# Filler matmuls on the tensor engine between real work in both stages, with the scalar engine's key-comparison copies moved later in the round

A Trainium2 kernel in raw Bass, reviewed for correctness before it was run.

## The reference

~~~python
import numpy as np
import jax
import jax.numpy as jnp
def _softmax(x, axis=-1):
    return jax.nn.softmax(x, axis=axis)
def _gelu(x):
    return jax.nn.gelu(x, approximate=True)
def _silu(x):
    return jax.nn.silu(x)
def _sigmoid(x):
    return jax.nn.sigmoid(x)
def _layernorm(x, axis=-1, eps=1e-05):
    m = jnp.mean(x, axis=axis, keepdims=True)
    v = jnp.var(x, axis=axis, keepdims=True)
    return (x - m) / jnp.sqrt(v + eps)
def _scatter_add(tgt, idx, src, axis=0):
    return tgt.at[idx].add(src)
def _segment_sum(src, seg, n):
    return jax.ops.segment_sum(src, seg, n)
kernel_name = 'mk_gnn_preln_d2_gnn_r64_6a6c5a'
def setup_inputs(seed: int=0):
    np.random.seed(seed)
    _w = jnp.asarray
    def _rec_inputs():
        import jax
        import jax.numpy as jnp
        _gk = jax.random.key(seed)
        x = -0.0007083 + 1.001 * jax.random.normal(jax.random.fold_in(_gk, 1), (100000, 48), jnp.float32)
        src = jax.random.randint(jax.random.fold_in(_gk, 2), (25000,), 0, 100000, jnp.int32)
        dst = jnp.minimum((100000 * jax.random.uniform(jax.random.fold_in(_gk, 3), (25000,)) ** 2.0).astype(jnp.int32), 99999)
        _o = jnp.argsort(dst, stable=True)
        src = src[_o]
        dst = dst[_o]
        edge_attr_40 = jax.random.uniform(jax.random.fold_in(_gk, 13), (25000, 40), jnp.float32, 0.0, 1)
        edge_type_8 = jax.random.randint(jax.random.fold_in(_gk, 15), (25000,), 0, 8, jnp.int32)
        edge_weight = jax.random.uniform(jax.random.fold_in(_gk, 16), (25000,), jnp.float32, 0.0, 6.99999)
        edge_weight1 = jax.random.uniform(jax.random.fold_in(_gk, 17), (25000, 1), jnp.float32, 0.0, 1)
        node_type_119 = jax.random.randint(jax.random.fold_in(_gk, 18), (100000,), 0, 119, jnp.int32)
        node_vec = jax.random.uniform(jax.random.fold_in(_gk, 19), (100000,), jnp.float32, 0.0, 1.49999)
        return (x, src, dst, edge_attr_40, edge_type_8, edge_weight, edge_weight1, node_type_119, node_vec)
    x, src, dst, edge_attr_40, edge_type_8, edge_weight, edge_weight1, node_type_119, node_vec = _rec_inputs()
    def _L0_gnn_setup():
        import jax, jax.numpy as jnp
        import numpy as np
        CUTOFF = 6.0
        LN_EPS = 1e-05
        key = jax.random.key(seed)
        ks = jax.random.split(key, 16)
        N, E, H, R, NEL, G = (50000, 12500, 48, 40, 119, 32)
        inp = {'h': jax.random.normal(ks[0], (N, H), jnp.float32), 'edge_index': jax.random.randint(ks[1], (2, E), 0, N, jnp.int64), 'edge_attr': jax.random.uniform(ks[2], (E, R), jnp.float32), 'distances': jax.random.uniform(ks[3], (E,), jnp.float32) * 7.0, 'atom_z': jax.random.randint(ks[4], (N,), 0, NEL, jnp.int64), 'node_mult': jax.random.uniform(ks[5], (N,), jnp.float32) + 0.5, 'batch': jnp.zeros((N,), jnp.int64), 'W1': jax.random.normal(ks[6], (H, R), jnp.float32) / np.sqrt(R), 'b1': jax.random.normal(ks[7], (H,), jnp.float32) * 0.01, 'W2': jax.random.normal(ks[8], (H, H), jnp.float32) / np.sqrt(H), 'b2': jax.random.normal(ks[9], (H,), jnp.float32) * 0.01, 'emb': jax.random.normal(ks[10], (NEL, G), jnp.float32) * 0.01, 'adaptW': jax.random.normal(ks[11], (G, G), jnp.float32) * 0.01, 'gamma': jnp.ones((H,), jnp.float32), 'beta': jnp.zeros((H,), jnp.float32)}
        return inp
    _L0_gnn_all = _L0_gnn_setup()
    _L0_gnn_in = {k: v for k, v in _L0_gnn_all.items() if k in ('W1', 'b1', 'W2', 'b2', 'emb', 'adaptW', 'gamma', 'beta')}
    del _L0_gnn_all
    def _L1_gnn_setup():
        import jax, jax.numpy as jnp
        import numpy as np
        N_NODES = 50000
        N_EDGES = 25000
        IN_FEAT = 48
        OUT_FEAT = 48
        NUM_RELS = 8
        key = jax.random.key(seed)
        ks = jax.random.split(key, 9)
        s1 = float(np.sqrt(2.0) * np.sqrt(6.0 / (IN_FEAT + IN_FEAT)))
        s2 = float(np.sqrt(2.0) * np.sqrt(6.0 / (IN_FEAT + OUT_FEAT)))
        return {'inputs': jax.random.normal(ks[0], (N_NODES, IN_FEAT), dtype=jnp.float32), 'norm': jax.random.uniform(ks[1], (N_EDGES, 1), dtype=jnp.float32), 'weight1': jax.random.uniform(ks[2], (NUM_RELS, IN_FEAT, IN_FEAT), jnp.float32, -s1, s1), 'weight2': jax.random.uniform(ks[3], (NUM_RELS, IN_FEAT, OUT_FEAT), jnp.float32, -s2, s2), 'bias1': jax.random.normal(ks[4], (IN_FEAT,), dtype=jnp.float32) * 0.1, 'bias2': jax.random.normal(ks[5], (OUT_FEAT,), dtype=jnp.float32) * 0.1, 'src': jax.random.randint(ks[6], (N_EDGES,), 0, N_NODES, dtype=jnp.int64) if jax.config.jax_enable_x64 else jax.random.randint(ks[6], (N_EDGES,), 0, N_NODES).astype(jnp.int32), 'dst': jax.random.randint(ks[7], (N_EDGES,), 0, N_NODES).astype(jnp.int32), 'rel_type': jax.random.randint(ks[8], (N_EDGES,), 0, NUM_RELS).astype(jnp.int32)}
    _L1_gnn_all = _L1_gnn_setup()
    _L1_gnn_in = {k: v for k, v in _L1_gnn_all.items() if k in ('weight1', 'weight2', 'bias1', 'bias2')}
    del _L1_gnn_all
    return {'x': x, 'src': src, 'dst': dst, 'edge_attr_40': edge_attr_40, 'edge_type_8': edge_type_8, 'edge_weight': edge_weight, 'edge_weight1': edge_weight1, 'node_type_119': node_type_119, 'node_vec': node_vec, 'L0_gnn_W1': _L0_gnn_in['W1'], 'L0_gnn_b1': _L0_gnn_in['b1'], 'L0_gnn_W2': _L0_gnn_in['W2'], 'L0_gnn_b2': _L0_gnn_in['b2'], 'L0_gnn_emb': _L0_gnn_in['emb'], 'L0_gnn_adaptW': _L0_gnn_in['adaptW'], 'L0_gnn_gamma': _L0_gnn_in['gamma'], 'L0_gnn_beta': _L0_gnn_in['beta'], 'L1_gnn_weight1': _L1_gnn_in['weight1'], 'L1_gnn_weight2': _L1_gnn_in['weight2'], 'L1_gnn_bias1': _L1_gnn_in['bias1'], 'L1_gnn_bias2': _L1_gnn_in['bias2']}
def reference(x, src, dst, edge_attr_40, edge_type_8, edge_weight, edge_weight1, node_type_119, node_vec, L0_gnn_W1, L0_gnn_b1, L0_gnn_W2, L0_gnn_b2, L0_gnn_emb, L0_gnn_adaptW, L0_gnn_gamma, L0_gnn_beta, L1_gnn_weight1, L1_gnn_weight2, L1_gnn_bias1, L1_gnn_bias2):
    import jax
    import jax.numpy as jnp
    def _L0_gnn_ref(h, edge_index, edge_attr, distances, atom_z, node_mult, batch, W1, b1, W2, b2, emb, adaptW, gamma, beta):
        import jax, jax.numpy as jnp
        import numpy as np
        CUTOFF = 6.0
        LN_EPS = 1e-05
        src, dst = (edge_index[0], edge_index[1])
        N = h.shape[0]
        gate = jax.nn.silu(edge_attr @ W1.T + b1) @ W2.T + b2
        ei = emb[atom_z[src]]
        ej = emb[atom_z[dst]]
        adapt_logit = jnp.sum(ei * (ej @ adaptW.T), axis=-1, keepdims=True)
        gate = gate + adapt_logit
        cw = jnp.where(distances < CUTOFF, 0.5 * (jnp.cos(jnp.pi * distances / CUTOFF) + 1.0), 0.0)
        mj = node_mult[dst]
        msg = gate * h[dst] * (cw * mj)[:, None]
        agg = jax.ops.segment_sum(msg, src, num_segments=N)
        tot = jax.ops.segment_sum(mj, src, num_segments=N)
        agg = agg / jnp.clip(tot, 1e-08, None)[:, None]
        x = h + agg
        mu = jnp.mean(x, axis=-1, keepdims=True)
        var = jnp.mean(jnp.square(x - mu), axis=-1, keepdims=True)
        return (x - mu) / jnp.sqrt(var + LN_EPS) * gamma + beta
    def _L1_gnn_ref(inputs, norm, weight1, weight2, bias1, bias2, src, dst, rel_type):
        import jax, jax.numpy as jnp
        import numpy as np
        N_NODES = 50000
        N_EDGES = 25000
        IN_FEAT = 48
        OUT_FEAT = 48
        NUM_RELS = 8
        h1 = jax.nn.relu(jnp.einsum('ni,rij->nrj', inputs, weight1) + bias1)
        h2 = jnp.einsum('nrj,rjo->nro', h1, weight2)
        msg = h2[src, rel_type] * norm
        agg = jax.ops.segment_sum(msg, dst, num_segments=inputs.shape[0])
        return jax.nn.relu(agg + bias2)
    edge_index = jnp.stack([src, dst])
    batch0 = jnp.zeros((100000,), jnp.int32)
    h = jnp.maximum(_layernorm(x, axis=-1), 0.0)
    x = x + _L0_gnn_ref(h, edge_index, edge_attr_40, edge_weight, node_type_119, node_vec, batch0, L0_gnn_W1, L0_gnn_b1, L0_gnn_W2, L0_gnn_b2, L0_gnn_emb, L0_gnn_adaptW, L0_gnn_gamma, L0_gnn_beta)
    h = jnp.maximum(_layernorm(x, axis=-1), 0.0)
    x = x + _L1_gnn_ref(h, edge_weight1, L1_gnn_weight1, L1_gnn_weight2, L1_gnn_bias1, L1_gnn_bias2, src, dst, edge_type_8)
    return x
_drawn_inputs = setup_inputs
def setup_inputs(seed=0):
    import zlib
    import numpy as np
    out = dict(_drawn_inputs(seed))
    spreads = {'L0_gnn_gamma': (1.0, 0.2), 'L0_gnn_beta': (0.0, 0.1)}
    factors = {'node_vec': 64.0,
     'L0_gnn_b1': 56.771,
     'L0_gnn_b2': 38.141,
     'L0_gnn_emb': 64.0,
     'L0_gnn_adaptW': 64.0,
     'L1_gnn_bias1': 5.931}
    for name, (base, spread) in spreads.items():
        noise = np.random.default_rng([zlib.crc32(name.encode()), seed]).standard_normal(out[name].shape)
        drawn = base * np.exp(spread * noise) if base else spread * noise
        out[name] = jnp.asarray(drawn.astype(out[name].dtype))
    for name, factor in factors.items():
        out[name] = (out[name] * factor).astype(out[name].dtype)
    return out
~~~

## The kernel before

This version passed the check below.

Parts that the change does not touch are left out, as marked.

~~~python
from contextlib import ExitStack
import concourse.bass as bass
from concourse import mybir
import numpy as np
F32 = mybir.dt.float32
I32 = mybir.dt.int32
BF16 = mybir.dt.bfloat16
ALU = mybir.AluOpType
ACT = mybir.ActivationFunctionType
AX_X = mybir.AxisListType.X
P = 128
N = 100000
E = 25000
H = 48
RAD = 40
NREL = 8
NTYPE = 119
GEMB = 32
CUTOFF = 6.0
EPS = 1e-5
TILES = 4
BE = TILES * P
NBLOCK = -(-E // BE)
COLS = NBLOCK * TILES
NR = 16
NP = NBLOCK * P * NR
NT = NP + TILES * P
NULL = N
assert NULL < NP
TW = H + 2
AW = H + 1
XW = 2 * AW
G = TILES + NR
LO = 2 * P
NHI = NP // LO
assert NHI * LO == NP
CW1 = NREL * H
KC = CW1 // P
OFF = -1.0e30
HALF = 64
PC = NR * H
HR = NR // 2
KEPT = PC + 2 * G
AHEAD = 34
ARRIVE = 8
LAG = 18
LAG1 = 4
AHEAD1 = 6
FIRST = 4
BEHIND = 2
STEPS = 14
PRERUN = FIRST + 2 * STEPS
T2S = 3
SKEW = 4
ROUNDS = NBLOCK + SKEW
assert SKEW % 2 == 0 and SKEW > T2S
FILLS = 14
RUN = 788
assert NT * XW % (FILLS * RUN) == 0
SLOTS = 4
RES = 38
POOL_SET = 16
CONSTS = 13
GROUP = 4
NBITS = 32
assert GROUP * NBITS == P
GROUPS = -(-NBLOCK // GROUP)
APART = -2.0 * NBITS
def place(t):
    return sum(P * (u + 1) for u in range(t))
WIN = place(TILES)
def build(nc, table, both, xt_in_dram, xn_in_dram, types, edge_src, edge_dst, src_rows, dst_rows, edge_feat, dist, norm, rel,
          w1t, b1, w2b, embt, adaptt, gamma, beta, rw1, rb1, rw2, rb2, out):
    agg0 = nc.dram_tensor("agg0", [2 * NT, AW], F32).ap()
    agg1 = nc.dram_tensor("agg1", [NT, H], F32).ap()
    kept = nc.dram_tensor("kept", [NBLOCK, P, KEPT], F32).ap()
    x_mid = nc.dram_tensor("x_mid", [NBLOCK, P, PC], F32).ap()
    low = nc.dram_tensor("low", [NBLOCK, BE], BF16).ap()
# ... lines 79 to 84 left out
    with ExitStack() as ctx:
        def sb(name, shape, dt=F32):
            return ctx.enter_context(nc.sbuf_tensor(name, shape, dt))
        def sem(name):
            return ctx.enter_context(nc.semaphore(name))
# ... lines 90 to 93 left out
        ident = sb("ident", [P, P])
        ident_bf = sb("ident_bf", [P, P], BF16)
        later = sb("later", [P, P], BF16)
        bit_of = sb("bit_of", [P, 1], I32)
# ... lines 98 to 111 left out
        rows = pair_of(sb, "rows", [P, BE], I32)
        same = pair_of(sb, "same", [P, WIN])
        t2 = ring_of(sb, T2S, "t2", [P, G, XW])
        kept_in = ring_of(sb, T2S, "kept_in", [P, TILES * H + KEPT])
# ... lines 116 to 138 left out
        msg1_t = sb("msg1_t", [P, BE // 2])
        msg1 = sb("msg1", [P, TILES, H])
        ahead1 = sb("ahead1", [P, TILES])
        turned1 = sb("turned1", [P, TILES])
# ... lines 143 to 152 left out
        with ExitStack() as stage_one:
            def sb1(name, shape, dt=F32):
                return stage_one.enter_context(nc.sbuf_tensor(name, shape, dt))
# ... lines 156 to 206 left out
            msum = sb1("msum", [P, TILES])
            msg = pair_of(sb1, "msg", [P, TILES, AW])
        x_res = sb("x_res", [P, RES * NR + TILES, H])
        def x_rows(b):
            if b < NBLOCK - RES:
                return x2[b % 2][:, :, :]
            at = (NBLOCK - 1 - b) * NR
            return x_res[:, at:at + G, :]
        halves = hid1[:, :, :, :].rearrange("p k h n -> p (k h n)")
        agg_last = [y[:, 0:NR, :].rearrange("p r h -> p (r h)"), ysq[:, 0:NR, :].rearrange("p r h -> p (r h)"),
                    halves[:, 0:PC], halves[:, PC:2 * PC]]
        x_last = [w[:, 0:PC] for w in (kept_in[0], kept_in[1], kept_in[2], t2[2][:, :, :].rearrange("p r w -> p (r w)"))]
        sums_in = ([(w[:, :, :].rearrange("p r h -> p (r h)"), 4) for w in (y, ysq, x2[0], x2[1])]
                   + [(hid1[:, :, :, :].rearrange("p k h n -> p (k h n)"), 7)])
        sums = [w[:, k * TILES * AW:(k + 1) * TILES * AW].rearrange("p (t w) -> p t w", w=AW)
                for w, fit in sums_in for k in range(fit)][0:LAG]
        x_beta = [v[:, 0:NR, :] for v in x2]
        out_sb = [t2[k // 2][:, :, :].rearrange("p r w -> p (r w)")[:, k % 2 * PC:(k % 2 + 1) * PC] for k in range(SLOTS)]
        def psum(name, shape):
            return ctx.enter_context(nc.psum_tensor(name, shape, F32))
        ps_t = psum("ps_t", [P, 512])
        ps_m = psum("ps_m", [P, 512])
        ps_qs = psum("ps_qs", [P, 2, 512])
        ps_q, ps_s = ps_qs[:, 0, :], ps_qs[:, 1, :]
        ps_flat = ps_qs[:, :, :].rearrange("p a n -> p (a n)")
        v = ps_flat[:, 0:G * H].rearrange("p (r h) -> p r h", h=H)
        ktot = ps_flat[:, G * H:G * H + G]
        yrstd = ps_flat[:, G * H + G:G * H + 2 * G]
        ps_sums1 = ps_m[:, BE // 2:BE // 2 + TILES * H]
        ps_k = pair_of(psum, "ps_k", [P, 2, 512])
        ps_c = ps_k[0]
        ps_l = [ps_k[1][:, a, 0:NHI] for a in range(2)]
        ps_h1 = ps_m[0:H, :]
        ps_dots = [ps_k[1][:, 0, 0:P], ps_k[1][:, 0, P:3 * P], ps_k[1][:, 1, 0:3 * P], ps_k[1][:, 0, 0:BE]]
        ps_gate = ps_s[:, BE // 2:BE // 2 + TILES * H]
        keys_in = pair_of(sem, "keys_in")
        nodes_in = ring_of(sem, ARRIVE, "nodes_in")
        rows_in = pair_of(sem, "rows_in")
        feat_in = pair_of(sem, "feat_in")
        lows_in = pair_of(sem, "lows_in")
        xt_in = pair_of(sem, "xt_in")
        xn_in = pair_of(sem, "xn_in")
        kept_stored = pair_of(sem, "kept_stored")
        chunk_in = ring_of(sem, T2S, "chunk_in")
        ends_in = ring_of(sem, T2S, "ends_in")
        kept_got = ring_of(sem, T2S, "kept_got")
        x_stored = pair_of(sem, "x_stored")
        last_in = ring_of(sem, SLOTS, "last_in")
        out_stored = ring_of(sem, SLOTS, "out_stored")
        names = ("idx_in consts_in types_in_done src_in_done rw1_in rb1_in wide_set agg1_set low_stored added0 added1 "
                 "pool_set vec_set act_set pe_set keys_set low_set "
                 "low_hot_done low_done zsel_done onehot_done turned_t_done onehot_t_done q_done logit_done "
                 "xsum_done ec_done ecsq_done var_e_done var_d_done std_done c_done rl_done sqd_done "
                 "dsum_done dc_done rsum_done pc_done same_done turned_done once_done coef_done rstd_done coef_r_done hdst_done "
                 "h1_done gate_in_done gate_done glog_done raw_done msum_done msg_done weight_done sums_done "
                 "sums_copied "
                 "asum_done ac_done asq_done arl_done avar_done arsum_done astd_done apc_done "
                 "tot_done rtot_done ktot_done u_done y_done ysq_done yssq_done yvar_done ystd_done yrstd_done ynrm_done "
                 "ygam_done x2_done x2b_done stat_done cen_done sq_done evar_done estd_done erstd_done rel_done "
                 "h2_done h2t_done h2t_copied k0_done k1_done k2_done relu0_done relu1_done relu2_done m1_done m1_copied "
                 "m1t_done msg1_done bits_done signs_done dots_done same1_done turned1_done once1_done sums1_done sums1_copied "
                 "x_beta_done out_done").split()
        S = {n: sem(n) for n in names}
        def need(eng, semaphore, value):
            if value > 0:
# ... lines 272 to 280 left out
        def _(sp):
            def bc(a, n):
                return a.rearrange("(o n) -> o n", o=1).to_broadcast([P, n])
            def load_feat(b):
                need(sp, S["h1_done"], b - 1)
                sp.dma_start(feat[b % 2][:, :], edge_feat[b]).then_inc(feat_in[b % 2], 16)
            def load_rows(b):
                need(sp, S["same_done"], b - 1)
                sp.dma_start(rows[b % 2][:, :], src_rows[b:b + 1, :].to_broadcast([P, BE])).then_inc(rows_in[b % 2], 16)
            def load_lows(b):
                need(sp, S["low_hot_done"], b - 1)
                sp.dma_start(lows[b % 2][:, :], low[b:b + 1, :].to_broadcast([P, BE])).then_inc(lows_in[b % 2], 16)
            def load_xt(c):
                need(sp, S["c_done"], c - 1)
# ... lines 295 to 362 left out
            def load_keys(k):
                need(sp, S["signs_done"], k - 1)
                for q in range(GROUP):
                    b = min(k * GROUP + q, NBLOCK - 1)
                    sp.dma_start(rows[k % 2][q * NBITS:(q + 1) * NBITS, :],
                                 dst_rows[b:b + 1, :].to_broadcast([NBITS, BE])).then_inc(keys_in[k % 2], 16)
            load_keys(0)
            load_keys(1)
            for i in range(SKEW, SKEW + T2S):
                load_wide(i)
            for i in range(ROUNDS):
                if i % GROUP == 2 and 2 <= i // GROUP + 2 < GROUPS:
                    load_keys(i // GROUP + 2)
                sp.wait_ge(S["x2_done"], i + 1)
# ... lines 377 to 400 left out
        def _(pool):
# ... lines 402 to 418 left out
            nc.gpsimd.iota(iota_lo[:, :], pattern=[[P, 2]], base=0, channel_multiplier=1,
                           allow_small_or_imprecise_dtypes=True).then_inc(S["pool_set"], 1)
            nc.gpsimd.iota(bit_of[:, :], pattern=[[0, 1]], base=0, channel_multiplier=1).then_inc(S["pool_set"], 1)
            pool.wait_ge(S["idx_in"], 32)
            gather(0)
            nc.gpsimd.iota(iota_hi[:, :], pattern=[[1, NHI]], base=0, channel_multiplier=0,
                           allow_small_or_imprecise_dtypes=True).then_inc(S["pool_set"], 1)
            nc.gpsimd.iota(iota_type[:, :], pattern=[[1, NTYPE]], base=0, channel_multiplier=0,
                           allow_small_or_imprecise_dtypes=True).then_inc(S["pool_set"], 1)
            nc.gpsimd.iota(iota_rel[:, :], pattern=[[1, NREL]], base=0, channel_multiplier=0,
                           allow_small_or_imprecise_dtypes=True).then_inc(S["pool_set"], 1)
            nc.gpsimd.iota(turn0_all[:, :], pattern=[[0, NBLOCK], [2 * P, TILES]], base=2 * NP + 1, channel_multiplier=2,
                           allow_small_or_imprecise_dtypes=True).then_inc(S["pool_set"], 1)
            nc.gpsimd.iota(turn1_all[:, :], pattern=[[0, NBLOCK], [P, TILES]], base=NP, channel_multiplier=1,
                           allow_small_or_imprecise_dtypes=True).then_inc(S["pool_set"], 1)
            nc.gpsimd.memset(gate_in[0][:, :], 1.0).then_inc(S["pool_set"], 1)
            nc.gpsimd.memset(gate_in[1][:, :], 1.0).then_inc(S["pool_set"], 1)
# ... lines 436 to 478 left out
                    need(pool, S["x2_done"], b - T2S + 1)
                pool.indirect_dma_start(t2[b % T2S][:, t, :], None, wide,
                                        bass.IndirectOffsetOnAxis(ap=src_all[:, c:c + 1], axis=0)).then_inc(ends_in[b % T2S], 16)
            def add1(b, t):
                c = b * TILES + t
                if t == 0:
                    pool.wait_ge(S["once1_done"], b + 1)
                    pool.wait_ge(S["sums1_copied"], b + 1)
                    need(pool, S["added1"], 16 * c)
                pool.indirect_dma_start(agg1, bass.IndirectOffsetOnAxis(ap=once1[b % LAG1][:, t:t + 1], axis=0),
                                        sums1[b % LAG1][:, t, :], None, compute_op=ALU.add).then_inc(S["added1"], 16)
            for b in range(AHEAD1):
                for t in range(TILES):
                    gather_wide(b, t)
            pool.wait_ge(S["agg1_set"], 16 * (NBLOCK + 1))
            for b in range(NBLOCK):
                for t in range(TILES):
                    add1(b, t)
                if b + AHEAD1 < NBLOCK:
                    for t in range(TILES):
                        gather_wide(b + AHEAD1, t)
            pool.wait_ge(S["added1"], 16 * COLS)
        @blk.tensor
        def _(pe):
            mm = nc.tensor.matmul
            pe.wait_ge(S["consts_in"], 16 * CONSTS)
            mm(ps_t[0:GEMB, 0:NTYPE], adaptt_sb[:, :], embt_sb[:, :], start=True, stop=True).then_inc(S["pe_set"], 1)
            pe.wait_ge(S["vec_set"], 1)
            mm(ps_q[0:NTYPE, 0:NTYPE], ada[:, :], embt_sb[:, :], start=True, stop=True).then_inc(S["pe_set"], 1)
            pe.wait_ge(S["pool_set"], POOL_SET + 6)
            pe.wait_ge(S["vec_set"], 4)
            def centred(c):
                need(pe, xt_in[c % 2], 16 * uses(c, 2))
                need(pe, S["rl_done"], c)
                need(pe, S["sqd_done"], c)
                for q in range(HR // 2):
                    last = mm(ps_c[:, 0, q * 2 * H:(q + 1) * 2 * H], xt[c % 2][0:2 * H, q * P:(q + 1) * P], centre[:, :],
                              start=True, stop=True)
                last.then_inc(S["c_done"], 1)
            def lookup(b, t):
                if t == 0:
                    pe.wait_ge(S["low_hot_done"], b + 1)
                need(pe, S["zsel_done"], b * TILES + t - 1)
                mm(ps_l[t % 2], low_hot[:, 0, t * P:(t + 1) * P], types_lo[:, 0, :], start=True, stop=False)
                mm(ps_l[t % 2], low_hot[:, 1, t * P:(t + 1) * P], types_lo[:, 1, :], start=False,
                   stop=True).then_inc(S["low_done"], 1)
            def h1(b):
                pe.wait_ge(feat_in[b % 2], 16 * uses(b, 2))
                need(pe, S["gate_in_done"], b)
                mm(ps_h1, w1t_sb[:, :], feat[b % 2][:, :], start=True, stop=True).then_inc(S["h1_done"], 1)
            def sums_within(ps, width, kept_same, m):
                for t in range(TILES):
                    for v in range(t, TILES):
                        at = place(v) + t * P
                        last = mm(ps[:, t * width:(t + 1) * width], kept_same[:, at:at + P], m[:, v, :],
                                  start=(v == t), stop=(v == TILES - 1))
                return last
            def sums0(b):
                pe.wait_ge(S["msg_done"], b + 1)
                pe.wait_ge(S["weight_done"], b + 1)
                pe.wait_ge(S["same_done"], b + 1)
                need(pe, S["sums_copied"], b)
                pe.wait_ge(S["glog_done"], b + 1)
                sums_within(ps_s, AW, same[b % 2], msg[b % 2]).then_inc(S["sums_done"], 1)
            h1(0)
            for t in range(TILES):
                lookup(0, t)
            centred(0)
            for b in range(NBLOCK):
                if b + 1 < NBLOCK:
                    lookup(b + 1, 0)
                    lookup(b + 1, 1)
                pe.wait_ge(S["onehot_done"], b + 1)
                need(pe, S["onehot_t_done"], b)
                for t in range(TILES):
                    last = nc.tensor.transpose(ps_t[0:NTYPE, t * P:(t + 1) * P], onehot[:, t, :], ident[:, :])
                last.then_inc(S["turned_t_done"], 1)
                if b > 0:
                    sums0(b - 1)
                pe.wait_ge(S["onehot_t_done"], b + 1)
                need(pe, S["logit_done"], b)
                for t in range(TILES):
                    last = mm(ps_q[:, t * NTYPE:(t + 1) * NTYPE], onehot_t[:, t * P:(t + 1) * P], q_sb[:, :], start=True, stop=True)
                last.then_inc(S["q_done"], 1)
                if b + 1 < NBLOCK:
                    lookup(b + 1, 2)
                    lookup(b + 1, 3)
                pe.wait_ge(S["gate_in_done"], b + 1)
                need(pe, S["sums_copied"], b)
                for t in range(TILES):
                    last = mm(ps_gate[:, t * H:(t + 1) * H], gate_in[b % 2][0:H + 1, t * P:(t + 1) * P], w2b_sb[0:H + 1, :],
                              start=True, stop=True)
                last.then_inc(S["gate_done"], 1)
                if b + 1 < NBLOCK:
                    h1(b + 1)
                    centred(b + 1)
            sums0(NBLOCK - 1)
            pe.wait_ge(S["rw1_in"], 3 * 16)
            pe.wait_ge(S["rb1_in"], 2 * 16 * NREL)
            def key_dots(b, t):
                at = slice(b % GROUP * NBITS, (b % GROUP + 1) * NBITS)
                bits = signs[b // GROUP % 2]
                mm(ps_dots[t], bits[at, t * P:(t + 1) * P], bits[at, 0:(t + 1) * P], start=True, stop=False)
                mm(ps_dots[t][:, t * P:(t + 1) * P], ident_bf[:, :], later[:, :], start=False, stop=True).then_inc(S["dots_done"], 1)
            for b in range(2, NBLOCK + 3):
                e, f = b - 2, b - 3
                if e < NBLOCK:
                    need(pe, S["msg1_done"], f)
                    pe.wait_ge(S["rel_done"], e + 1)
                    pe.wait_ge(S["h2_done"], e + 1)
                    need(pe, S["h2t_copied"], e)
                    for q in range(TILES // 2):
                        last = nc.tensor.transpose(ps_t[:, q * P:(q + 1) * P],
                                                   h2[:, 2 * q:2 * q + 2, :].rearrange("p t w -> p (t w)"), ident[:, :])
                    last.then_inc(S["h2t_done"], 1)
                if f >= 0:
                    pe.wait_ge(S["m1_copied"], f + 1)
                    need(pe, S["msg1_done"], f)
                    for t in range(TILES // 2):
                        last = nc.tensor.transpose(ps_t[:, BE // 2 + t * P:BE // 2 + (t + 1) * P], msg1_t[:, t * P:(t + 1) * P], ident[:, :])
                    last.then_inc(S["m1t_done"], 1)
                if e < NBLOCK:
                    pe.wait_ge(S["h2t_copied"], e + 1)
                    for k in range(KC):
                        if k == 0:
                            need(pe, S["relu2_done"], e)
                        if k == 1:
                            need(pe, S["same1_done"], TILES * e)
                        if k == 2:
                            pe.wait_ge(S["relu0_done"], e + 1)
                        for h in range(2):
                            last = mm(ps_k[k % 2][:, h, 0:BE // 2], rw1_sb[HALF * h:HALF * h + H + NREL, k * P:(k + 1) * P],
                                      h2_t[HALF * h:HALF * h + H + NREL, :], start=True, stop=True)
                        last.then_inc(S[f"k{k}_done"], 1)
                if f >= 0:
                    pe.wait_ge(S["same1_done"], TILES * (f + 1))
                    pe.wait_ge(S["msg1_done"], f + 1)
                    need(pe, S["sums1_copied"], f)
                    pe.wait_ge(S["m1_copied"], f + 1)
                    sums_within(ps_sums1, H, same[f % 2], msg1).then_inc(S["sums1_done"], 1)
                if e < NBLOCK:
                    pe.wait_ge(S["signs_done"], e // GROUP + 1)
                    pe.wait_ge(S["relu1_done"], e + 1)
                    for t in range(TILES - 1):
                        key_dots(e, t)
                    need(pe, S["m1_copied"], e)
                    for k in range(KC):
                        pe.wait_ge(S[f"relu{k}_done"], e + 1)
                        for h in range(2):
                            last = mm(ps_m[HALF * h:HALF * (h + 1), 0:BE // 2], rw2_sb[:, k, :], hid1[:, k, h, :],
                                      start=(k == 0), stop=(k == KC - 1))
                    last.then_inc(S["m1_done"], 1)
                    pe.wait_ge(S["same1_done"], TILES * e + 2)
                    key_dots(e, TILES - 1)
        @blk.scalar
        def _(act):
            A = nc.scalar.activation
            act.wait_ge(S["pool_set"], POOL_SET)
            act.wait_ge(S["vec_set"], 5)
            A(cw_b[:, :], cw_a[:, :], ACT.Sin, bias=half_pi[:, :], scale=-float(np.pi) / CUTOFF).then_inc(S["act_set"], 1)
            act.wait_ge(S["consts_in"], 16 * CONSTS)
            def hidden(c):
                s = c % 2
                act.wait_ge(S["c_done"], c + 1)
                need(act, S["pc_done"], c - 1)
                need(act, S["var_d_done"], c - 1)
                A(sqd[s][:, 0:HR, :].rearrange("p r f -> p (r f)"), ps_c[:, 0, 0:HR * H], ACT.Square)
                A(rl[s][:, 0:HR, :].rearrange("p r f -> p (r f)"), ps_c[:, 0, 0:HR * H], ACT.Relu)
                act.wait_ge(S["dc_done"], c + 1)
                A(sqd[s][:, HR:NR, :], dc[:, :, :], ACT.Square).then_inc(S["sqd_done"], 1)
                A(rl[s][:, HR:NR, :], dc[:, :, :], ACT.Relu).then_inc(S["rl_done"], 1)
            def gate_hidden(b):
                act.wait_ge(S["h1_done"], b + 1)
                need(act, S["gate_done"], b - 1)
                A(gate_in[b % 2][0:H, :], ps_h1, ACT.Silu, bias=b1_sb[0:H, :], scale=1.0).then_inc(S["gate_in_done"], 1)
            def sums0_copy(b):
                act.wait_ge(S["sums_done"], b + 1)
                need(act, S["added0"], 16 * TILES * (b - LAG + 1))
                nc.scalar.copy(sums[b % LAG][:, :, :].rearrange("p t w -> p (t w)"), ps_s[:, 0:TILES * AW]).then_inc(S["sums_copied"], 1)
            gate_hidden(0)
            hidden(0)
            for b in range(NBLOCK):
                act.wait_ge(nodes_in[b % ARRIVE], 16 * TILES * uses(b, ARRIVE))
                need(act, S["sums_done"], b - 1)
                nc.scalar.copy(msg[b % 2][:, :, H:AW], nodes[b % AHEAD][:, :, H:H + 1]).then_inc(S["weight_done"], 1)
                act.wait_ge(S["ec_done"], b + 1)
                need(act, S["var_e_done"], b)
# ... lines 666 to 678 left out
            sums0_copy(NBLOCK - 1)
            def same1_copy(b, t):
                act.wait_ge(S["dots_done"], b * TILES + max(t + 1, 2))
                if t == 0:
                    need(act, S["sums1_done"], b - 1)
                    need(act, S["turned1_done"], b)
                n = P * (t + 1)
                A(same[b % 2][:, place(t):place(t) + n], ps_dots[t], ACT.Relu, bias=1.0 - NBITS,
                  accum_out=ahead1[:, t:t + 1]).then_inc(S["same1_done"], 1)
            for b in range(-1, ROUNDS):
# ... lines 689 to 695 left out
                    nc.scalar.copy(h2_t[:, :], ps_t[:, 0:BE // 2]).then_inc(S["h2t_copied"], 1)
                if 0 <= g < NBLOCK:
                    act.wait_ge(S["m1t_done"], g + 1)
                    need(act, S["sums1_done"], g)
                    for t in range(TILES):
                        c = g * TILES + t
                        last = A(msg1[:, t, :], ps_t[:, BE // 2 + t * HALF:BE // 2 + t * HALF + H], ACT.Copy, scale=norm_all[:, c:c + 1])
                    last.then_inc(S["msg1_done"], 1)
                if a < NBLOCK:
                    act.wait_ge(S["ac_done"], a + 1)
                    need(act, S["avar_done"], a)
                    A(asq[:, :, :], ac[:, :, :], ACT.Square).then_inc(S["asq_done"], 1)
                    need(act, S["apc_done"], a)
                    A(arl[:, :, :], ac[:, :, :], ACT.Relu).then_inc(S["arl_done"], 1)
                if 0 <= f < NBLOCK:
                    act.wait_ge(S["k0_done"], f + 1)
                    need(act, S["m1_done"], f)
                    A(hid1[:, 0, :, :], ps_k[0][:, :, 0:BE // 2], ACT.Relu).then_inc(S["relu0_done"], 1)
                if 0 <= e < NBLOCK:
                    act.wait_ge(S["cen_done"], e + 1)
                    need(act, S["evar_done"], e)
                    A(sq[:, :, :], cen[:, :, :], ACT.Square).then_inc(S["sq_done"], 1)
                if 0 <= f < NBLOCK:
                    act.wait_ge(S["k1_done"], f + 1)
                    A(hid1[:, 1, :, :], ps_k[1][:, :, 0:BE // 2], ACT.Relu).then_inc(S["relu1_done"], 1)
                    act.wait_ge(S["k2_done"], f + 1)
                    A(hid1[:, 2, :, :], ps_k[0][:, :, 0:BE // 2], ACT.Relu).then_inc(S["relu2_done"], 1)
                if 0 <= b:
                    act.wait_ge(S["y_done"], b + 1)
                    need(act, S["yssq_done"], b)
                    A(ysq[:, r, :], y[:, r, :], ACT.Square).then_inc(S["ysq_done"], 1)
                if 0 <= f < NBLOCK:
                    same1_copy(f, 0)
                    same1_copy(f, 1)
                if a < NBLOCK:
                    act.wait_ge(S["avar_done"], a + 1)
                    need(act, kept_got[a % T2S], 16 * chunk_uses(a))
                    var_at = TILES * H + PC + G
                    A(kept_in[a % T2S][:, var_at - G:var_at - G + TILES], kept_in[a % T2S][:, var_at:var_at + TILES], ACT.Sqrt, bias=eps[:, :],
                      scale=1.0 / H).then_inc(S["astd_done"], 1)
                if 0 <= e < NBLOCK:
                    act.wait_ge(S["evar_done"], e + 1)
                    need(act, S["erstd_done"], e)
                    A(estd[:, :], evar[:, :], ACT.Sqrt, bias=eps[:, :], scale=1.0 / H).then_inc(S["estd_done"], 1)
                if 0 <= b:
                    act.wait_ge(S["yvar_done"], b + 1)
                    need(act, S["yrstd_done"], b)
                    A(ystd[:, r], yvar[:, r], ACT.Sqrt, bias=eps_sq[:, :], scale=1.0 / H).then_inc(S["ystd_done"], 1)
                if 0 <= e < NBLOCK:
                    act.wait_ge(S["erstd_done"], e + 1)
                    need(act, S["h2t_done"], e)
                    for t in range(TILES):
                        last = A(h2[:, t, 0:H], cen[:, t, :], ACT.Relu, scale=erstd[:, t:t + 1])
                    last.then_inc(S["h2_done"], 1)
                if 0 <= f < NBLOCK:
                    same1_copy(f, 2)
                    act.wait_ge(S["m1_done"], f + 1)
                if 0 <= g < NBLOCK:
                    act.wait_ge(S["sums1_done"], g + 1)
                    need(act, S["added1"], 16 * TILES * (g - LAG1 + 1))
                    nc.scalar.copy(sums1[g % LAG1][:, :, :].rearrange("p t w -> p (t w)"), ps_sums1).then_inc(S["sums1_copied"], 1)
                if 0 <= f < NBLOCK:
                    need(act, S["m1t_done"], f)
                    nc.scalar.copy(msg1_t[:, :], ps_m[:, 0:BE // 2]).then_inc(S["m1_copied"], 1)
                    same1_copy(f, 3)
            for b in range(NBLOCK):
                s = b % SLOTS
                act.wait_ge(S["out_done"], b + 1)
                act.dma_start(out_chunks[b], out_sb[s][:, :]).then_inc(out_stored[s], 16)
        @blk.vector
        def _(dve):
            V = nc.vector
            def cols(a, n):
                return a.unsqueeze(2).to_broadcast([P, a.shape[1], n])
            def each(a, n):
                return a.unsqueeze(1).to_broadcast([P, n, a.shape[1]])
            dve.wait_ge(S["src_in_done"], 16)
            V.tensor_scalar(low_int[:, :], src_in[:, :], LO - 1, None, ALU.bitwise_and).then_inc(S["low_set"], 1)
            dve.wait_ge(S["low_set"], 1)
            V.tensor_copy(low_sb[:, :], low_int[:, :]).then_inc(S["low_set"], 1)
            dve.wait_ge(S["types_in_done"], 16)
            V.tensor_copy(types_lo[:, :, :].rearrange("p k n -> p (k n)"), types_in[:, :])
            dve.wait_ge(S["idx_in"], 32)
            V.tensor_scalar(hi_int[:, :], src_all[:, :], 8, None, ALU.logical_shift_right).then_inc(S["keys_set"], 1)
            V.tensor_scalar(key_all[:, :], src_all[:, :], 2.0, 1.0, ALU.mult, ALU.add).then_inc(S["keys_set"], 1)
            dve.wait_ge(S["keys_set"], 2)
            V.tensor_copy(hi_all[:, :], hi_int[:, :]).then_inc(S["keys_set"], 1)
# ... lines 783 to 791 left out
            dve.wait_ge(S["pool_set"], POOL_SET + 4)
            V.tensor_copy(ident_bf[:, :], ident[:, :])
            V.tensor_scalar(bit_of[:, :], bit_of[:, :], NBITS - 1, None, ALU.bitwise_and)
            V.tensor_scalar(later[:, :], upto[:, BE - P:BE], -APART, APART, ALU.mult, ALU.add)
            V.tensor_tensor(centre[:, :], centre[:, :], ident[0:2 * H, 0:2 * H], ALU.add).then_inc(S["vec_set"], 1)
            V.tensor_scalar(cw_all[:, :], dist_sb[:, :], -1.0, CUTOFF, ALU.mult, ALU.min).then_inc(S["act_set"], 1)
            V.tensor_scalar(cw_b[:, :], dist_sb[:, :], CUTOFF, None, ALU.min).then_inc(S["act_set"], 1)
            dve.wait_ge(S["act_set"], 2)
            V.tensor_tensor(cw_a[:, :], cw_all[:, :], cw_b[:, :], ALU.max).then_inc(S["vec_set"], 1)
# ... lines 801 to 822 left out
            def same_up_to(b, keys, counts, t0=0, t1=TILES):
                for t in range(t0, t1):
                    n = P * (t + 1)
                    at = place(t)
                    last = V.scalar_tensor_tensor(out=same[b % 2][:, at:at + n], in0=rows[b % 2][:, 0:n],
                                                  scalar=keys[:, b * TILES + t:b * TILES + t + 1], in1=upto[:, BE - n:BE],
                                                  op0=ALU.is_equal, op1=ALU.mult, accum_out=counts[:, t:t + 1])
# ... lines 830 to 841 left out
            for b in range(NBLOCK):
# ... lines 843 to 849 left out
                V.tensor_tensor(onehot[:, :, :], each(iota_type[:, :], TILES),
                                node[:, :, H + 1:H + 2].bitcast(I32).to_broadcast([P, TILES, NTYPE]),
                                ALU.is_equal).then_inc(S["onehot_done"], 1)
                V.tensor_reduce(xsum[:, :], node[:, :, 0:H], AX_X, ALU.add).then_inc(S["xsum_done"], 1)
                dve.wait_ge(rows_in[s], 16 * uses(b, 2))
                need(dve, S["sums_done"], b - 1)
                same_up_to(b, src_all, ahead, 0, 2)
                same_up_to(b, src_all, ahead, 2, 3)
# ... lines 858 to 913 left out
                dve.wait_ge(S["msum_done"], b + 1)
                need(dve, S["sums_done"], b - 1)
                V.scalar_tensor_tensor(out=msg[s][:, :, 0:H], in0=cols(msum[:, :], H), scalar=-1.0 / H, in1=raw[:, :, :], op0=ALU.mult,
                                       op1=ALU.add).then_inc(S["msg_done"], 1)
            S2 = TILES * H
            ST, ES = S2 + PC, S2 + PC + G
            for b in range(-1, ROUNDS):
# ... lines 921 to 956 left out
                if yes:
                    dve.wait_ge(S["ktot_done"], b + 1)
                    need(dve, S["x2_done"], b)
                    V.tensor_tensor(v[:, r, :], on[:, r, AW:AW + H], cols(ktot[:, r], H), ALU.mult).then_inc(S["u_done"], 1)
                if 0 <= e < NBLOCK:
                    dve.wait_ge(S["stat_done"], e + 1)
# ... lines 963 to 966 left out
                    V.tensor_tensor(h2[:, :, H:H + NREL], each(iota_rel[:, :], TILES),
                                    rel_all[:, e * TILES:(e + 1) * TILES].unsqueeze(2).to_broadcast([P, TILES, NREL]),
                                    ALU.is_equal).then_inc(S["rel_done"], 1)
                if yes:
# ... lines 971 to 974 left out
                    V.tensor_tensor(y[:, r, :], v[:, r, :], kin[:, 0:S2 + PC].rearrange("p (r f) -> p r f", f=H)[:, r, :], ALU.add).then_inc(S["y_done"], 1)
                if 0 <= b < NBLOCK + GROUP - 1 and b % GROUP == 1:
                    dve.wait_ge(S["bits_done"], b // GROUP + 1)
                    V.tensor_scalar(signs[b // GROUP % 2], rows[b // GROUP % 2][:, :], 2.0, -1.0, ALU.mult,
# ... lines 979 to 992 left out
                if 0 <= d < NBLOCK:
                    dve.wait_ge(S["same1_done"], TILES * (d + 1))
                    V.scalar_tensor_tensor(out=turned1[:, :], in0=ahead1[:, :], scalar=1.0, in1=turn1_all[:, d * TILES:(d + 1) * TILES],
                                           op0=ALU.is_gt, op1=ALU.mult).then_inc(S["turned1_done"], 1)
                if 0 <= b < NBLOCK and b % GROUP == 0:
                    k = b // GROUP
                    dve.wait_ge(keys_in[k % 2], 16 * GROUP * uses(k, 2))
# ... lines 1000 to 1034 left out
            for b in range(NBLOCK):
                s = b % SLOTS
                stored = (NBLOCK - RES - 1 - s) // SLOTS + 1
                dve.wait_ge(last_in[s], 16 * uses(b, SLOTS) + 16 * min(uses(b, SLOTS), stored))
                mid = x_last[s][:, :].rearrange("p (r h) -> p r h", r=NR) if b < NBLOCK - RES else x_rows(b)[:, TILES:G, :]
                V.tensor_tensor(x_beta[b % 2][:, :, :], mid, each(beta_b[:, :], NR),
# ... lines 1041 to 1046 left out
def kernel(**inputs):
# ... lines 1048 to 1098 left out
    for name, v in arrays.items():
        v = np.ascontiguousarray(v)
        given[f"in_{name}"] = v
        aps.append(nc.dram_tensor(f"in_{name}", v.shape, mybir.dt.from_np(v.dtype), kind="ExternalInput").ap())
    out = nc.dram_tensor("out_0", (NP, H), F32, kind="ExternalOutput").ap()
# ... lines 1104 to 1107 left out
~~~

## The change

The tensor engine's clock falls back when the array sits idle, so the change issues short runs of dummy identity matmuls (`keep_clock`) wherever the engine would otherwise wait. The dummies write to PSUM banks picked as unused at that point: `ps_idle` in stage one, `ps_idle1` and `ps_spare` in stage two. An extra wait on `relu1_done` frees the stage-two bank before the sums. The first two `same1_copy` calls move behind the `h2` activations, so the scalar engine reaches the latency-critical activations sooner.

~~~diff
--- before.py
+++ after.py
@@ -236,8 +236,11 @@
         ps_k = pair_of(psum, "ps_k", [P, 2, 512])
         ps_c = ps_k[0]
         ps_l = [ps_k[1][:, a, 0:NHI] for a in range(2)]
         ps_h1 = ps_m[0:H, :]
+        ps_idle = ps_k[0][:, 1, :]
+        ps_idle1 = ps_k[1][:, 1, :]
+        ps_spare = ps_k[1][:, 0, :]
         ps_dots = [ps_k[1][:, 0, 0:P], ps_k[1][:, 0, P:3 * P], ps_k[1][:, 1, 0:3 * P], ps_k[1][:, 0, 0:BE]]
         ps_gate = ps_s[:, BE // 2:BE // 2 + TILES * H]
         keys_in = pair_of(sem, "keys_in")
         nodes_in = ring_of(sem, ARRIVE, "nodes_in")
@@ -506,8 +509,12 @@
             pe.wait_ge(S["vec_set"], 1)
             mm(ps_q[0:NTYPE, 0:NTYPE], ada[:, :], embt_sb[:, :], start=True, stop=True).then_inc(S["pe_set"], 1)
             pe.wait_ge(S["pool_set"], POOL_SET + 6)
             pe.wait_ge(S["vec_set"], 4)
+            spin = ident_bf[:, :].unsqueeze(1).to_broadcast([P, TILES, P])
+            def keep_clock(ps, n):
+                for _ in range(n):
+                    mm(ps, ident_bf[:, :], spin, start=True, stop=True)
             def centred(c):
                 need(pe, xt_in[c % 2], 16 * uses(c, 2))
                 need(pe, S["rl_done"], c)
                 need(pe, S["sqd_done"], c)
@@ -525,11 +532,13 @@
             def h1(b):
                 pe.wait_ge(feat_in[b % 2], 16 * uses(b, 2))
                 need(pe, S["gate_in_done"], b)
                 mm(ps_h1, w1t_sb[:, :], feat[b % 2][:, :], start=True, stop=True).then_inc(S["h1_done"], 1)
-            def sums_within(ps, width, kept_same, m):
+            def sums_within(ps, width, kept_same, m, ps_spin):
                 for t in range(TILES):
                     for v in range(t, TILES):
+                        if v == t and t > 0:
+                            keep_clock(ps_spin, 1)
                         at = place(v) + t * P
                         last = mm(ps[:, t * width:(t + 1) * width], kept_same[:, at:at + P], m[:, v, :],
                                   start=(v == t), stop=(v == TILES - 1))
                 return last
@@ -538,17 +547,19 @@
                 pe.wait_ge(S["weight_done"], b + 1)
                 pe.wait_ge(S["same_done"], b + 1)
                 need(pe, S["sums_copied"], b)
                 pe.wait_ge(S["glog_done"], b + 1)
-                sums_within(ps_s, AW, same[b % 2], msg[b % 2]).then_inc(S["sums_done"], 1)
+                sums_within(ps_s, AW, same[b % 2], msg[b % 2], ps_idle).then_inc(S["sums_done"], 1)
             h1(0)
             for t in range(TILES):
                 lookup(0, t)
             centred(0)
             for b in range(NBLOCK):
+                keep_clock(ps_idle, 3)
                 if b + 1 < NBLOCK:
                     lookup(b + 1, 0)
                     lookup(b + 1, 1)
+                keep_clock(ps_idle, 1)
                 pe.wait_ge(S["onehot_done"], b + 1)
                 need(pe, S["onehot_t_done"], b)
                 for t in range(TILES):
                     last = nc.tensor.transpose(ps_t[0:NTYPE, t * P:(t + 1) * P], onehot[:, t, :], ident[:, :])
@@ -568,11 +579,14 @@
                 for t in range(TILES):
                     last = mm(ps_gate[:, t * H:(t + 1) * H], gate_in[b % 2][0:H + 1, t * P:(t + 1) * P], w2b_sb[0:H + 1, :],
                               start=True, stop=True)
                 last.then_inc(S["gate_done"], 1)
+                keep_clock(ps_idle, 1)
                 if b + 1 < NBLOCK:
                     h1(b + 1)
+                    keep_clock(ps_idle, 1)
                     centred(b + 1)
+                    keep_clock(ps_idle, 1)
             sums0(NBLOCK - 1)
             pe.wait_ge(S["rw1_in"], 3 * 16)
             pe.wait_ge(S["rb1_in"], 2 * 16 * NREL)
             def key_dots(b, t):
@@ -614,9 +628,10 @@
                     pe.wait_ge(S["same1_done"], TILES * (f + 1))
                     pe.wait_ge(S["msg1_done"], f + 1)
                     need(pe, S["sums1_copied"], f)
                     pe.wait_ge(S["m1_copied"], f + 1)
-                    sums_within(ps_sums1, H, same[f % 2], msg1).then_inc(S["sums1_done"], 1)
+                    need(pe, S["relu1_done"], min(e + 1, NBLOCK))
+                    sums_within(ps_sums1, H, same[f % 2], msg1, ps_idle1).then_inc(S["sums1_done"], 1)
                 if e < NBLOCK:
                     pe.wait_ge(S["signs_done"], e // GROUP + 1)
                     pe.wait_ge(S["relu1_done"], e + 1)
                     for t in range(TILES - 1):
@@ -629,8 +644,9 @@
                                       start=(k == 0), stop=(k == KC - 1))
                     last.then_inc(S["m1_done"], 1)
                     pe.wait_ge(S["same1_done"], TILES * e + 2)
                     key_dots(e, TILES - 1)
+                    keep_clock(ps_spare, 3)
         @blk.scalar
         def _(act):
             A = nc.scalar.activation
             act.wait_ge(S["pool_set"], POOL_SET)
@@ -723,11 +739,8 @@
                 if 0 <= b:
                     act.wait_ge(S["y_done"], b + 1)
                     need(act, S["yssq_done"], b)
                     A(ysq[:, r, :], y[:, r, :], ACT.Square).then_inc(S["ysq_done"], 1)
-                if 0 <= f < NBLOCK:
-                    same1_copy(f, 0)
-                    same1_copy(f, 1)
                 if a < NBLOCK:
                     act.wait_ge(S["avar_done"], a + 1)
                     need(act, kept_got[a % T2S], 16 * chunk_uses(a))
                     var_at = TILES * H + PC + G
@@ -747,8 +760,10 @@
                     for t in range(TILES):
                         last = A(h2[:, t, 0:H], cen[:, t, :], ACT.Relu, scale=erstd[:, t:t + 1])
                     last.then_inc(S["h2_done"], 1)
                 if 0 <= f < NBLOCK:
+                    same1_copy(f, 0)
+                    same1_copy(f, 1)
                     same1_copy(f, 2)
                     act.wait_ge(S["m1_done"], f + 1)
                 if 0 <= g < NBLOCK:
                     act.wait_ge(S["sums1_done"], g + 1)
~~~

## The check

The check is the build for the chip, then a run in the instruction-level simulator with its race detector on. The run must end, and the outputs must be finite and agree with the reference within bounds. The ways it can end:

A. it passes
B. a data race: two accesses to the same memory (SBUF, PSUM or DRAM) that nothing orders, a PSUM bank conflict among them
C. a semaphore race: a wait that different increments can meet, or an increment or clear that is not ordered with a wait and can change what the wait sees
D. deadlock or hang: instructions wait on each other for ever, whether the build finds the cycle, the simulator stops, or the run times out
E. NaN or inf turns up in an output or on the way
F. wrong values: finite, but they differ from the reference by more than the check allows
G. a read of memory that was never written or still holds another tile's data, or an access out of bounds
H. the build refuses the kernel: no space, an operand or instruction that the hardware rules do not allow, or a check of the builder such as low-precision accumulation
I. the chip stops the program with an error

## The review, before the run

**PSUM targets of the dummies, by risk**

`ps_spare = ps_k[1][:, 0, :]` deserves the least trust. With `TILES = 4` and `P = 128`, `BE` is 512. The last entry of `ps_dots` is `ps_k[1][:, 0, 0:BE]`, which is that whole bank. `spin` is `[P, 4, 128]`, so each dummy writes all 512 columns with `start=True`.

The order on the tensor engine at the end of a stage-two trip is:
- `pe.wait_ge(S["same1_done"], TILES * e + 2)`
- `key_dots(e, TILES - 1)`, which writes the bank and increments `dots_done` to `4e + 4`
- `keep_clock(ps_spare, 3)`, with no wait in between

The reader is the scalar engine's `same1_copy(f, 3)`. It waits only for `dots_done >= 4f + 4` and then reads `ps_dots[3]`. Nothing makes the three dummies wait for `same1_done = 4e + 4`. Nothing makes the reader wait for the dummies either, since they increment nothing.

The preceding wait, at `4e + 2`, covers only the reads of `ps_dots[0]` and `ps_dots[1]`. The next wait on `same1_done` that covers the read of `ps_dots[3]` is `need(pe, S["same1_done"], TILES * e)` before k1 of the following trip. That comes after the dummies.

So from `e = 0` a tensor-engine write and a scalar-engine read meet unordered on one bank and all four quadrants. The Trainium skill's PSUM page describes this as a collision that the hardware does not arbitrate.

The values would be wrong as well. If the dummies land first, the bank holds identity blocks of 0 and 1. `Relu` with bias `1.0 - NBITS = -31` then gives 0 everywhere, which empties tile 3 of `same` and zeroes `ahead1[:, 3]`. The detector should report the missing order before any comparison of outputs.

**Places checked and found safe**

- `ps_idle = ps_k[0][:, 1, :]` in stage one: `centred` and `hidden` touch only `ps_c[:, 0, ...]`, and `ps_l` lies in `ps_k[1]`. In stage two k0 writes the bank from the same engine, in order.
- `ps_idle1 = ps_k[1][:, 1, :]` inside `sums_within`: the reads of k1's result are covered by the new `need(pe, S["relu1_done"], min(e + 1, NBLOCK))`. The read of `ps_dots[2]` for block f is covered by `same1_done >= TILES * (f + 1)`. `key_dots(e, 2)` refills the bank only afterwards.
- Accumulation groups: the dummy sits at `v == t and t > 0`, between closed groups and in another bank. It clears no bits that a live sum needs.
- `ident_bf`: the vector engine writes it before the `centre` add that increments `vec_set`. The tensor engine waits for `vec_set >= 4` before any dummy; `cw_a`, the next increment, is the one the scalar engine awaits as 5.
- New wait on `relu1_done`: k0, k1 and k2 of e are issued before it, and the scalar engine reaches `relu1` without needing `sums1_done` of that f. At `e = NBLOCK` the `min` caps the target at a value that is reached. No cycle.
- Moved `same1_copy(f, 0)` and `(f, 1)`: they still precede the wait for `m1_done`, and their dots are issued before m1. `turned1` already waited for all four copies, the last at the end of the round, so the vector engine gains no new cycle.
- Semaphore counts: the dummies increment nothing, and `same1_done` still gains 4 per block in tile order.
- Shapes: 128 stationary columns and 512 moving columns fit one bank in fp32. The zero-step 3-D moving operand against a 2-D output is a small risk of refusal at build.

**Chances:** A 2%, B 86%, C 1%, D 2%, E 1%, F 5%, G 1%, H 2%, I 0%.

Forecast: B.

## The result

The version failed with a data race.

~~~text
PsumBankConflict: PSUM bank conflict (core 0): Activation READ(ps_k_1) and the earlier PE WRITE(ps_k_1) both use PSUM bank 6, partitions 0-31, and nothing orders them: the earlier instruction is PE instruction #2230 and engine Activation is only synchronized with PE instructions through #2227. Two engines may not access one 2048-byte PSUM bank within the same 32-partition quadrant at the same time, reads included and whether or not their bytes overlap (here partitions 0-127 on PE and 0-127 on Activation): the bank is one single-ported RAM per partition and the hardware does not arbitrate. On trn2 the NEFF runs to completion and NRT reports TRAINIUM_NC_ERROR_TYPE_PSUM_COLLISION (NRT_EXEC_COMPLETED_WITH_ERR, code 1004), a colliding read can return corrupted data and a colliding Activation or DVE write is mostly dropped; measured for every pairing of a PE write, an Activation read or write and a DVE read or write in one block, clean across quadrants and across banks. Order the two with a semaphore wait, or put them on different banks. (neuron-cc's scheduler fences such pairs, in a pass concourse does not run; Tile serializes the accesses to each PSUM bank.)
Prior Instruction I-7307 :  PE Matmult out=[dt.float32@ps_k_1_set:[[1024, 128], [1, 512]]] in=[dt.bfloat16@ident_bf_set:[[128, 128], [0, 4], [1, 128]], dt.bfloat16@ident_bf_set:[[128, 128], [1, 128]]] start_tensor_calc=True stop_tensor_calc=True tile_size=(128, 128) tile_position=(0, 0) 
Current Instruction I-11682 : ACT Activation wait:S[dots_done]>=4 out=[dt.float32@same_0_set+768:[[1280, 128], [1, 512]], dt.float32@ahead1_set+3:[[4, 128], [1, 1]]] in=[dt.float32@ps_k_1_set:[[1024, 128], [1, 512]], -31, 1, 0] func=ActivationFunctionType.Relu  update:S[same1_done]++1
~~~

## The repair

A later version passed the same check. Against the failing version:

~~~diff
--- before.py
+++ after.py
@@ -638,20 +638,20 @@
                         key_dots(e, t)
                     need(pe, S["m1_copied"], e)
                     for k in range(KC):
                         pe.wait_ge(S[f"relu{k}_done"], e + 1)
                         for h in range(2):
                             last = mm(ps_m[HALF * h:HALF * (h + 1), 0:BE // 2], rw2_sb[:, k, :], hid1[:, k, h, :],
                                       start=(k == 0), stop=(k == KC - 1))
                     last.then_inc(S["m1_done"], 1)
                     pe.wait_ge(S["same1_done"], TILES * e + 2)
+                    keep_clock(ps_spare, 3)
                     key_dots(e, TILES - 1)
-                    keep_clock(ps_spare, 3)
         @blk.scalar
         def _(act):
             A = nc.scalar.activation
             act.wait_ge(S["pool_set"], POOL_SET)
             act.wait_ge(S["vec_set"], 5)
             A(cw_b[:, :], cw_a[:, :], ACT.Sin, bias=half_pi[:, :], scale=-float(np.pi) / CUTOFF).then_inc(S["act_set"], 1)
             act.wait_ge(S["consts_in"], 16 * CONSTS)
             def hidden(c):
                 s = c % 2
~~~

## Why

**The lines at fault.** In the stage-two loop of the tensor engine the changed trip ends with:

- `pe.wait_ge(S["same1_done"], TILES * e + 2)`
- `key_dots(e, TILES - 1)`
- `keep_clock(ps_spare, 3)`

`ps_spare` is `ps_k[1][:, 0, :]`. The output of `key_dots(e, 3)` is `ps_dots[3]`, which is `ps_k[1][:, 0, 0:BE]`. With `BE` = 4 × 128 = 512 fp32, both names cover one whole 2 KiB bank. If the banks are given out in code order (`ps_t` 0, `ps_m` 1, `ps_qs` 2 and 3, `ps_k[0]` 4 and 5), it is bank 6, the one in the message.

**The order of events.** The second matmul of `key_dots(e, 3)` raises `dots_done` to 4e + 4. The three dummies follow at once, with no wait and no increment. The scalar engine's `same1_copy(f, 3)` waits for `dots_done` = 4f + 4 and then reads all 512 columns. That value says only that the dots are written. It says nothing of the dummies issued after them, and the dummies do not wait for the read. The tensor engine's next wait on the increment that this read makes is `need(pe, S["same1_done"], TILES * e)` before `k1` of the following trip.

**The message.** The reader waits for `dots_done>=4` and writes `same_0` at +768 and `ahead1` at +3. `place(3)` is 128 + 256 + 384 = 768, so this is `same1_copy(0, 3)` of block 0. The writer's operands, `ident_bf` with a `[0, 4]` step and `ident_bf` again, mark a dummy. The scalar engine is synchronized through PE instruction #2227, and the write is #2230. Three apart fits the third dummy, if #2227 is the last matmul of `key_dots(0, 3)` and each matmul counts once.

**The data.** The fault also concerns values. Each dummy has `start=True` and writes four identity blocks. If the copy reads them, ReLU with bias 1 − 32 = −31 makes all 512 results and `ahead1[:, 3]` zero. The run stopped before any output comparison, so no wrong value was shown.

**The repair.** It moves one line: `keep_clock(ps_spare, 3)` now stands after the wait for `same1_done` and before `key_dots(e, TILES - 1)`.

At that point the bank is free. The reads of `ps_dots[0]` and `ps_dots[1]`, which share it, are finished by `same1_done >= 4e + 2`. The read of `k1`'s result is finished by the earlier wait for `relu1_done` at e + 1. `ps_dots[2]` lies in the other bank of `ps_k[1]`.

The first matmul of `key_dots(e, 3)` has `start=True` over all 512 columns, so it overwrites the dummies. Matmuls complete in program order, so the increment to 4e + 4 now covers the dummies too. The existing wait in `same1_copy` therefore orders them. This cures the race and the possible loss of data, and does not merely silence the checker. The repaired version passed the same check.

**What has no part in it.** The `ps_idle` dummies, the `ps_idle1` dummies with the added wait on `relu1_done`, and the moved `same1_copy(f, 0)` and `(f, 1)` all remain in the passing version. If the failing run stopped at the reported read, it could not have reached the `ps_idle1` dummies. They start in the trip with e = 1, after a `k1` that waits for `same1_done` = 4, the value the reported read itself produces. Only the passing run clears them.

**Not settled.** Neither run shows whether the dummies keep the clock up or what they cost in time.

## On a chip

Yes: the Trainium skill's PSUM page says that a matmul write and a ScalarE read on one bank and quadrant at the same time are not arbitrated, that the run then ends with status 1004, and that colliding reads mostly get wrong data. By the code, even without overlap in time, a dummy that lands before the copy replaces the dots and makes tile 3 of `same` zero. Neither was run on a chip.

## The review in hindsight

The review named the fault and the letter. The deciding step was to resolve both names to addresses: `ps_dots[3]` is `ps_k[1][:, 0, 0:BE]`, `BE` is 512, and `ps_spare` is the same bank. It then asked what orders the dummies against `same1_copy(f, 3)` in each direction. It found that the dummies increment nothing, that the wait at `4e + 2` covers only the first two reads, and that the next covering wait comes in the following trip.

It placed the fault at `e = 0`, which the message bears out through `same_0` at +768 and `dots_done>=4`. It also worked out the damage to the data, which the run stopped too early to show.

One line marked safe needs a step to follow. That `vec_set >= 4` covers the write of `ident_bf` depends on which increment is the fourth, and some of the vector engine's lines there are left out; the review's step back from `cw_a`, which the scalar engine awaits as 5 in a version that passed, supports it. The passing version keeps those dummies and raised nothing. The small risk it gave to the zero-step moving operand did not come about: the build accepted it.

## What to carry to other kernels

When filler writes are added to a PSUM bank, list every reader and every other writer of that bank under all its aliases and find the wait that ends the last access. Check too that no accumulation group is open there, since a filler matmul with `start=True` clears its bits. A semaphore raised before the filler tells the reader nothing of the filler. Do this per bank and quadrant, since disjoint columns do not help.
